# A change to a kernel

A Trainium2 kernel in raw Bass. Each change is traced through the code before it is run; then its result is given, and at the end why.

## The inputs

The reference program's inputs, by name, type and shape:

~~~text
x: float32 [16, 256, 256]
ctx_1024: float32 [16, 256, 256]
fside_BxSxS_0: float32 [16, 256, 256]
mask_Bx1x1xS2_ik0: int32 [16, 1, 1, 256]
mask_Bx16xSxS_bk1: bool [16, 16, 256, 256]
L0_attn_Wq: float32 [256, 256]
L0_attn_Wk: float32 [256, 256]
L0_attn_Wv: float32 [256, 256]
L0_attn_Wo: float32 [256, 256]
L0_xattn_Wq: float32 [256, 256]
L0_xattn_bq: float32 [256]
L0_xattn_Wk: float32 [256, 256]
L0_xattn_bk: float32 [256]
L0_xattn_Wv: float32 [256, 256]
L0_xattn_bv: float32 [256]
L0_xattn_Wo: float32 [256, 256]
L0_xattn_bo: float32 [256]
L0_ffn_w_router: float32 [256, 64]
L0_ffn_b_router: float32 [64]
L0_ffn_we_gate: float32 [64, 256, 128]
L0_ffn_we_up: float32 [64, 256, 128]
L0_ffn_we_down: float32 [64, 128, 256]
L0_ffn_ws_gate: float32 [256, 128]
L0_ffn_ws_up: float32 [256, 128]
L0_ffn_ws_down: float32 [128, 256]
L1_attn_Wq: float32 [256, 256]
L1_attn_bq: float32 [256]
L1_attn_Wk: float32 [256, 256]
L1_attn_bk: float32 [256]
L1_attn_Wv: float32 [256, 256]
L1_attn_bv: float32 [256]
L1_attn_Wo: float32 [256, 256]
L1_attn_bo: float32 [256]
L1_xattn_Wq: float32 [1024, 256]
L1_xattn_bq: float32 [1024]
L1_xattn_Wk: float32 [1024, 256]
L1_xattn_bk: float32 [1024]
L1_xattn_Wgk: float32 [1024, 256]
L1_xattn_bgk: float32 [1024]
L1_xattn_Wv: float32 [1024, 256]
L1_xattn_bv: float32 [1024]
L1_xattn_Wgv: float32 [1024, 256]
L1_xattn_bgv: float32 [1024]
L1_xattn_Wo: float32 [256, 1024]
L1_xattn_bo: float32 [256]
L1_ffn_gate_w: float32 [8, 256]
L1_ffn_w1: float32 [8, 1024, 256]
L1_ffn_w2: float32 [8, 256, 1024]
~~~

## The kernel

This version passes the check below. Parts that the changes do not touch are left out, as marked.

~~~python
from contextlib import ExitStack
import concourse.bass as bass
from concourse import mybir
F32 = mybir.dt.float32
BF16 = mybir.dt.bfloat16
F16 = mybir.dt.float16
F32R = mybir.dt.float32r
I32 = mybir.dt.int32
U32 = mybir.dt.uint32
U8 = mybir.dt.uint8
ACT = mybir.ActivationFunctionType
ALU = mybir.AluOpType
AX = mybir.AxisListType
P = 128
B, S, D = 16, 256, 256
H = 16
TT = S // P
DC = D // P
# ... lines 19 to 25 left out
PLAN_BLOCKS = {"L0_ffn": 160, "L1_ffn": 39}
# ... lines 27 to 46 left out
class KeyValues:
# ... lines 48 to 60 left out
    def sb(self, ctx, name, shape, dt=F32):
        return ctx.enter_context(self.nc.sbuf_tensor(f"{self.tag}_{name}", shape, dt))
    def sem(self, name):
        self.sems.append(self.nc.alloc_semaphore(name=f"{self.tag}_{name}"))
        return self.sems[-1]
# ... lines 66 to 114 left out
    def list_pool(self, pool, begun):
        def split_weight(i):
            pool.wait_ge(self.w_rounded, i + 1)
            pool.tensor_tensor(self.w_lo[i][:, :, :], self.stages[i], self.w_hi[i][:, :, :].bitcast(F32), ALU.subtract).then_inc(self.w_split, 1)
        def split_sources(j):
            pool.wait_ge(self.lx_rounded, j + 1)
            pool.tensor_tensor(self.lx_lo[j % 2][0][:, :, :], self.raws[j % 2][0], self.lx_hi[j % 2][0][:, :, :].bitcast(F32), ALU.subtract)
            pool.tensor_tensor(self.lx_lo[j % 2][1][:, :, :], self.raws[j % 2][1], self.lx_hi[j % 2][1][:, :, :].bitcast(F32), ALU.subtract).then_inc(self.lx_split, 1)
# ... lines 123 to 130 left out
    def list_scalar(self, act):
        act.sem_inc(self.lk_taken, self.RING)
        for r in range(self.RING):
            act.sem_inc(self.lk_kept[r], 16)
# ... lines 135 to 251 left out
    def scalar(self, act):
        act.sem_inc(self.k_taken, self.RING)
        for r in range(self.RING):
            act.sem_inc(self.k_kept[r], 16)
# ... lines 256 to 288 left out
    def begin_values(self, dve):
        dve.sem_inc(self.v_taken, self.RING)
        for r in range(self.RING):
            dve.sem_inc(self.v_kept[r], 16)
    def split_weight(self, dve, i):
        dve.wait_ge(self.w_rounded, i + 1)
        dve.tensor_tensor(self.w_lo[i][:, :, :], self.w[i - 2][:, :, :], self.w_hi[i][:, :, :].bitcast(F32), ALU.subtract).then_inc(self.w_split, 1)
    def split_sources(self, dve, i):
# ... lines 297 to 299 left out
        dve.tensor_tensor(self.x_lo[u][1][:, :, :], self.x[u][1][:, :, :], self.x_hi[u][1][:, :, :].bitcast(F32), ALU.subtract).then_inc(self.x_split, 1)
# ... lines 301 to 308 left out
def wide_attention_phase(nc, c, x_res, ident, ins, kv):
# ... lines 310 to 312 left out
    with ExitStack() as ctx:
        def sb(name, shape, dt=F32):
            return ctx.enter_context(nc.sbuf_tensor(f"{n_}_{name}", shape, dt))
        own_sems = []
        def sem(name):
            own_sems.append(nc.alloc_semaphore(name=f"{n_}_{name}"))
            return own_sems[-1]
        s_ps = [ctx.enter_context(nc.psum_tensor(f"{n_}_scores{i}", [P, 2, c.keys], F32)) for i in range(2)]
        t_ps = [ctx.enter_context(nc.psum_tensor(f"{n_}_turned{i}", [P, 512], F32)) for i in range(2)]
# ... lines 322 to 394 left out
        def exists(b):
            return not isinstance(b, int) or 0 <= b < B
# ... lines 397 to 410 left out
        with nc.Block() as block:
            @block.sync
            def _(sp):
# ... lines 414 to 425 left out
                def next_mask(b, s):
                    ahead, s_ahead = later(b, s, 2)
                    if exists(ahead):
                        sp.wait_ge(m_ready, ahead * NS + s_ahead + 1)
                        sp.sem_inc(mask_tick, 1)
# ... lines 431 to 440 left out
                def body(b, u):
                    for g in range(PAIRS):
                        next_mask(b, g * TT)
                        if exists(b + 1):
                            if not (isinstance(b, int) and b == -1 and g < KR):
                                sp.wait_ge(k_split, b * PAIRS + g + KR + 1)
                            if g == 0 and not (isinstance(b, int) and b == -1):
                                sp.wait_ge(a_ready[BANK[O7]], made(b, O7))
                                sp.sem_inc(values_tick, 1)
# ... lines 450 to 455 left out
            def _(pool):
                def rest_of_keys(b, g):
                    if exists(b):
                        pool.wait_ge(k_rounded, b * PAIRS + g + 1)
                        pool.tensor_tensor(kT[1][:, g % KR, :], k_raw[:, g % KR, :], kT[0][:, g % KR, :].bitcast(F32), ALU.subtract).then_inc(k_split, 1)
# ... lines 461 to 475 left out
                def body(b, u):
                    for s in range(NS):
                        if exists(b):
                            pool.wait_ge(r_ready, b * NS + s + 1)
                            pool.tensor_tensor(p[:, s % 4, :, :], p[:, s % 4, :, :], rsum[:, s % 2, :, None].to_broadcast([P, 2, c.keys]), ALU.mult).then_inc(n_ready, 1)
# ... lines 481 to 488 left out
            def _(dve):
                for k in range(2):
                    dve.sem_inc(a_free[k], 1)
# ... lines 492 to 519 left out
                def a_bank(b, use):
# ... lines 521 to 523 left out
                    dve.sem_inc(a_free[BANK[use]], 1)
# ... lines 525 to 535 left out
                def rest_of_rows(b):
# ... lines 537 to 539 left out
                    if rows is not None:
                        dve.tensor_tensor(zT[1][:, :, :], rows[:, :].rearrange("p (g q) -> p g q", q=S), zT[0][:, :, :].bitcast(F32), ALU.subtract).then_inc(a_free[BANK[Z]], 1)
                def rest_of_values(b, use, u):
# ... lines 543 to 545 left out
                    if rows is not None:
                        slot = y_slot(use, u)
                        dve.tensor_tensor(yT[1][:, slot, :], rows[:, 0:S], yT[0][:, slot, :].bitcast(F32), ALU.subtract).then_inc(a_free[BANK[use]], 1)
                def rest_of_query_weights():
                    dve.wait_ge(w_rounded, 1)
                    dve.scalar_tensor_tensor(wq[1][:, :, :], raw_wq, c.scale, wq[0][:, :, :].bitcast(F32), ALU.mult, ALU.subtract).then_inc(w_split, 1)
                def rest_of_output_weights():
                    dve.wait_ge(w_rounded, 2)
                    dve.tensor_tensor(wo[1][:, :, :], raw_wo, wo[0][:, :, :].bitcast(F32), ALU.subtract).then_inc(w_split, 1)
# ... lines 555 to 643 left out
            def _(pe):
# ... lines 645 to 673 left out
                def output_rows(step, u, t, first):
                    b = step + of(OUT)
                    if not exists(b):
                        if (t, first) == (0, 0):
                            pe.wait_ge(a_free[BANK[OUT]], emptied(step, OUT) - 1)
                            pe.sem_inc(a_ready[BANK[OUT]], 1)
# ... lines 680 to 693 left out
                def use_bank(step, use, u):
                    b = step + of(use)
                    k = BANK[use]
                    if not exists(b):
                        pe.wait_ge(a_free[k], emptied(step, use) - 1)
                        pe.sem_inc(a_ready[k], 1)
# ... lines 700 to 711 left out
                    if use == O0:
                        pe.wait_ge(v_in[u], b // 2 * 16 + 16 if isinstance(b, int) else (b - u) * 8 + 16)
# ... lines 714 to 745 left out
def narrow_attention_phase(nc, c, x_res, ident, ins, x_rest):
# ... lines 747 to 749 left out
    with ExitStack() as ctx:
        def sb(name, shape, dt=F32):
            return ctx.enter_context(nc.sbuf_tensor(f"{n}_{name}", shape, dt))
        own_sems = []
        def sem(name):
            own_sems.append(nc.alloc_semaphore(name=f"{n}_{name}"))
            return own_sems[-1]
        bank = [ctx.enter_context(nc.psum_tensor(f"{n}_bank{i}", [P, 512], F32)) for i in range(8)]
# ... lines 758 to 857 left out
        def exists(b):
            return not isinstance(b, int) or 0 <= b < B
# ... lines 860 to 872 left out
        def hold(eng, b, g):
            if exists(b) and c.held:
# ... lines 875 to 877 left out
                eng.sem_inc(hold_tick, 1)
                eng.affine_select(blocks, blocks, [[0, 2 * TT], [1, P]], ALU.is_ge, 0.0, base=0, channel_multiplier=-1).then_inc(p_held, 1)
        with nc.Block() as block:
# ... lines 881 to 895 left out
            def _(pool):
# ... lines 897 to 921 left out
                def key_bias(b):
                    if exists(b):
# ... lines 924 to 929 left out
                        pool.tensor_tensor(bkk[:, :, :], bk[:, None, :].to_broadcast([P, TT, D]), kept[:, :, None].to_broadcast([P, TT, D]), ALU.mult).then_inc(bkk_ready, 1)
                def split_weights():
                    for i, (key, w) in enumerate((("wq", wq), ("wk", wk), ("wv", wv), ("wo", wo))):
                        pool.wait_ge(w_rounded, i + 1)
                        pool.tensor_tensor(split[key][1][:, :, :], w[:, :, :], split[key][0][:, :, :].bitcast(F32), ALU.subtract).then_inc(w_split, 1)
                def split_source(b, u):
                    if exists(b):
                        pool.wait_ge(src_rounded, b + 1)
                        pool.tensor_tensor(src_of[u][1][:, :, :], srcT[u][:, :, :], src_of[u][0][:, :, :].bitcast(F32), ALU.subtract).then_inc(src_split, 1)
                def rope(b, raw, raw_ready, padded, padded_ready):
                    if exists(b):
# ... lines 941 to 946 left out
                        for t in range(TT):
                            for to, of in ((slice(0, half), slice(half, c.dk)), (slice(half, c.dk), slice(0, half))):
                                pool.tensor_tensor(s[:, t, :, to], r[:, t, :, of], sin[:, t, None, to].to_broadcast([P, H, half]), ALU.mult)
                            pool.tensor_tensor(m[:, t, :, :], r[:, t, :, :], cos[:, t, None, :].to_broadcast([P, H, c.dk]), ALU.mult)
# ... lines 951 to 976 left out
            def _(dve):
                for k in range(2):
                    dve.sem_inc(a_free[k], 1)
                dve.sem_inc(s_taken, FREE)
                dve.sem_inc(t_taken, FREE)
                def statistics(b):
                    if exists(b):
                        if x_rest and not (isinstance(b, int) and b < FIRST):
                            dve.wait_ge(x_rest, 16)
                        for t in range(TT):
                            dve.bn_stats(stats[:, t, :], x_res[:, bass.ds(b * TT + t, 1), :])
# ... lines 988 to 991 left out
                def normalise(b, u):
                    if exists(b):
                        dve.wait_ge(rstd_ready, b + 1)
                        for t in range(TT):
                            e = dve.tensor_scalar(z[u][:, t, :], x_res[:, bass.ds(b * TT + t, 1), :], mv[:, t, 0:1], rstd[:, t:t + 1], ALU.subtract, ALU.mult)
# ... lines 997 to 1000 left out
                if c.keymask:
                    dve.tensor_scalar(keep[:, :, :], mask_i[:, :, :], 0, None, ALU.not_equal)
                    dve.tensor_scalar(drop[:, :, :], mask_i[:, :, :], 0, MASKED / c.scale, ALU.is_equal, ALU.mult).then_inc(keep_ready, 1)
                dve.wait_ge(gp_set, 12 if c.keymask else 11)
                def maxima(b, g):
                    if exists(b):
                        for h in (2 * g, 2 * g + 1):
                            dve.wait_ge(s_full, b * H + h + 1)
                            scores = s_ps[SLOT[h]]
                            if c.causal:
                                dve.tensor_reduce(mp[:, 0, h, MAX:MAX + 1], scores[:, 0:P], AX.X, ALU.max, negate=True)
                                e = dve.tensor_reduce(mp[:, 1, h, MAX:MAX + 1], scores[:, P:3 * P], AX.X, ALU.max, negate=True)
                            else:
                                e = dve.tensor_reduce(mp[:, :, h, MAX], scores[:, :].rearrange("p (t k) -> p t k", k=S), AX.X, ALU.max, negate=True)
# ... lines 1015 to 1021 left out
                def a_bank(step, use):
# ... lines 1023 to 1025 left out
                    dve.sem_inc(a_free[use % 2], 1)
                def by_head(ap):
                    return ap.rearrange("p t (h d) -> p t h d", d=c.dk)
                def take_rows(step, use, bias, out, raw=None, raw_ready=None, padded_ready=None):
                    b = step + OF[use]
                    if raw is not None and exists(b) and not (isinstance(b, int) and b == 0):
# ... lines 1032 to 1044 left out
                def take_kept_keys(step):
# ... lines 1046 to 1052 left out
                    for t in range(TT):
                        e = dve.scalar_tensor_tensor(kp[:, t, :, 0:c.dk], by_head(rows)[:, t], kept[:, t:t + 1], by_head(bkk[:, :, :])[:, t], ALU.mult, ALU.add)
                    e.then_inc(a_free[K1 % 2], 1)
                def take_rest(step, use, pieces, rounded):
# ... lines 1057 to 1060 left out
                    if rows is not None:
                        dve.tensor_tensor(pieces[1][:, :, :], rows[:, :].rearrange("p (g q) -> p g q", q=S), pieces[0][:, :, :].bitcast(F32), ALU.subtract).then_inc(a_free[use % 2], 1)
                def divide(step):
# ... lines 1064 to 1070 left out
                    for t in range(TT):
                        dve.tensor_tensor(yn[:, t, :].rearrange("p (h d) -> p h d", d=c.dk), tiles[t][:, :, 0:c.dk],
                                          rsum[:, t, :, None].to_broadcast([P, H, c.dk]), ALU.mult).then_inc(a_free[(YT0, YT1)[t] % 2], 1)
# ... lines 1074 to 1110 left out
            def _(act):
# ... lines 1112 to 1116 left out
                def copy_out(step, use, dst):
# ... lines 1118 to 1120 left out
                    else:
                        act.sem_inc(a_free[use % 2], 1)
# ... lines 1123 to 1126 left out
                def round_source(b, u):
                    if exists(b):
                        act.wait_ge(src_in[u], src_count(b, u))
                        if not (isinstance(b, int) and b < 2):
# ... lines 1131 to 1156 left out
            def _(pe):
                def pair_of_heads(b, u, g):
# ... lines 1159 to 1175 left out
                    pe.sem_inc(tick, 1)
# ... lines 1177 to 1202 left out
                def use_bank(step, u, use):
                    b = step + OF[use]
                    k = use % 2
                    if not exists(b):
                        pe.wait_ge(a_free[k], emptied(step, use) - 1)
                        pe.sem_inc(a_ready[k], 1)
# ... lines 1209 to 1226 left out
                    if use == Q1 and isinstance(step, int) and step == -2:
                        pe.wait_ge(loaded, 16 * len(loads))
                        pe.wait_ge(gp_set, 12 if c.keymask else 11)
                    if use in (Q1, K1, V1):
                        pe.wait_ge(a_free[Z % 2], emptied(b - 2, Z))
                        if isinstance(b, int) and b == 0:
# ... lines 1233 to 1248 left out
                    if use == OUT:
                        if isinstance(b, int) and b == 0:
# ... lines 1251 to 1253 left out
                    if use in (Y0, Y1):
                        pe.sem_inc(tick, 1)
# ... lines 1256 to 1261 left out
                    elif use in (Q1, K1, V1, OUT):
# ... lines 1263 to 1271 left out
                    elif use in (Q2A, Q2B, K2A, K2B):
# ... lines 1273 to 1277 left out
                    elif use in (M0, M1):
# ... lines 1279 to 1282 left out
                    elif use in (Y0, Y1):
                        values = v[b % 2 if isinstance(b, int) else (u if use == Y0 else 1 - u)]
# ... lines 1285 to 1304 left out
def expert_phase(nc, layer, x_res, ident, ins, zs, ys, kv_task, out):
    moe0 = layer == "L0_ffn"
# ... lines 1307 to 1311 left out
    NF = F // P
    RB = S
    NB = PLAN_BLOCKS[layer]
    U = 5 if moe0 else 2
# ... lines 1316 to 1320 left out
    ROW = D if moe0 else D + E
    with ExitStack() as ctx:
        def sb(name, shape, dt=F32):
            return ctx.enter_context(nc.sbuf_tensor(f"{n}_{name}", shape, dt))
        own_sems = []
        def sem(name):
            own_sems.append(nc.alloc_semaphore(name=f"{n}_{name}"))
            return own_sems[-1]
        bank = [ctx.enter_context(nc.psum_tensor(f"{n}_bank{i}", [P, 512], F32)) for i in range(8)]
        t_ps, y_ps, h_ps = bank[0:2], bank[2:4], bank[4:8]
# ... lines 1331 to 1360 left out
        iota = rb("iota", [P, max(P, 2 * NB)], F16)
        token = rb("token", [P, TILES])
        filler = rb("filler", [P, 2 * NB])
# ... lines 1364 to 1422 left out
        with nc.Block() as block:
            @block.sync
            def _(sp):
                for dst, key in rloads:
                    sp.dma_start(dst[:], ins[key]).then_inc(loaded, 16)
                with sp.Fori(0, B // 2, 1) as pair:
                    for u in range(2):
                        sp.wait_ge(z_ready, pair * 2 + u + 1)
                        sp.dma_start(zs[:, 0:D].rearrange("(b t p) d -> b p t d", t=TT, p=P)[bass.ds(pair * 2 + u, 1)].rearrange("b p t d -> p (b t) d"), z[u][:, :, :]).then_inc(z_kept[u], 16)
# ... lines 1432 to 1436 left out
            def _(pool):
# ... lines 1438 to 1446 left out
                def shared_form(b):
                    pool.wait_ge(s_gated, b + 2)
                    pool.tensor_tensor(s_part[:, :], s_both[:, 0, :], s_sig[:, :], ALU.mult)
                    pool.drain()
                    pool.wait_ge(s_down, b + 1)
                    pool.tensor_tensor(s_hid[:, :], s_part[:, :], s_both[:, 1, :], ALU.mult).then_inc(s_formed, 1)
# ... lines 1453 to 1455 left out
                def weigh(b):
                    pool.wait_ge(chosen_ready, b + 1)
                    pool.tensor_tensor(gate[:, b * TT:(b + 1) * TT, :], chosen[b % 2][:, :, :], sc2[b % 2][:, :, :], ALU.mult).then_inc(sc_used, 1)
                def put(b):
                    pool.wait_ge(numbered, b + 1)
                    pool.tensor_tensor(place[:, b * TT:(b + 1) * TT, :], before_me[b % 2][:, :, :], chosen[b % 2][:, :, :], ALU.mult).then_inc(placed, 1)
# ... lines 1462 to 1473 left out
            def _(dve):
                dve.sem_inc(t_act, 1)
                dve.sem_inc(sc_used, 2)
                dve.sem_inc(placed, 2)
                if moe0:
                    for q in (s_gated, s_formed, s_down, s_taken, s_added):
                        dve.sem_inc(q, 1)
# ... lines 1481 to 1488 left out
                def normalise(seq):
# ... lines 1490 to 1493 left out
                    for t in range(TT):
                        e = dve.tensor_scalar(z[seq % 2][:, t, :], x_res[:, seq * TT + t, :], mv[:, t, 0:1], rstd[:, t:t + 1], ALU.subtract, ALU.mult)
# ... lines 1496 to 1507 left out
                def choose(b):
                    dve.wait_ge(sc_ready, b + 1)
                    if moe0:
# ... lines 1511 to 1522 left out
                        dve.tensor_tensor(msk[:, :, :].rearrange("p t (g e) -> p (t g) e", e=8), swb[:, :, :].rearrange("p t (g e) -> p (t g) e", e=8),
                                          left[:, :, :].rearrange("p t g -> p (t g)")[:, :, None].to_broadcast([P, TT * 8, 8]), ALU.mult)
# ... lines 1525 to 1554 left out
            def _(act):
# ... lines 1556 to 1567 left out
                def shared_take(b):
                    act.wait_ge(s_down, b + 2)
                    act.wait_ge(s_added, b + 1)
                    act.activation(s_y[:, :, :], y_ps[0][:, :].rearrange("p (t d) -> p t d", d=D), ACT.Copy).then_inc(s_taken, 1)
# ... lines 1572 to 1580 left out
            def _(pe):
# ... lines 1582 to 1602 left out
                def shared_down(b):
                    if moe0:
                        pe.wait_ge(s_formed, b + 2)
                        pe.wait_ge(s_taken, b + 1)
                        for t in range(TT):
                            e = pe.matmul(y_ps[0][:, t * D:(t + 1) * D], s_hid[:, t * P:(t + 1) * P], ws2[:, :], start=True, stop=True)
# ... lines 1609 to 1626 left out
        def sb(name, shape, dt=F32):
            return bctx.enter_context(nc.sbuf_tensor(f"{n}_{name}", shape, dt))
        NH, LISTED, RING = 2 * NB, TILES * K, 8
# ... lines 1630 to 1658 left out
        if moe0:
# ... lines 1660 to 1663 left out
            w2 = [w[:, DC * W1:].rearrange("p (f d) -> p f d", d=D) for w in w_all]
        else:
            w1 = [sb(f"w1_{i}", [P, DC, W1]) for i in range(U)]
            w2 = [sb(f"w2_{i}", [P, NF, D]) for i in range(U)]
        xin_flat = sb("xin", [P, U * TT * ROW])
        xin = [xin_flat[:, i * TT * ROW:(i + 1) * TT * ROW].rearrange("p (t d) -> p t d", d=ROW) for i in range(U)]
        PIECES = 1 if moe0 else 2
        TYPE = F32 if moe0 else F32R
        xT = [[sb(f"xT{i}_{p}", [P, DC, RB], TYPE) for p in range(PIECES)] for i in range(2)]
        hid = [[sb(f"hid{i}_{p}", [P, NF, RB], TYPE) for p in range(PIECES)] for i in range(2)]
        if not moe0:
            w1_of = [[sb(f"w1_{i}_{p}", [P, DC, W1], F32R) for p in range(2)] for i in range(2)]
            w2_of = [[sb(f"w2_{i}_{p}", [P, NF, D], F32R) for p in range(2)] for i in range(2)]
            w1_rounded = sem("w1_rounded")
# ... lines 1678 to 1686 stand in the diff
        if keys:
            by_chunk = "p (c n) -> p c n"
            keys.begin_list(bctx, bank[0:4], [xin_flat[:, 0:DC * keys.inner].rearrange(by_chunk, c=DC), w_flat[:, 0:DC * keys.inner].rearrange(by_chunk, c=DC)],
                            [[yo[0][:, :, :], yo[1][:, :, :]], [yo[2][:, :, :], yo[3][:, :, :]]])
        x_in = [sem(f"x_in{i}") for i in range(U)]
        w1_in = [sem(f"w1_in{i}") for i in range(WR if moe0 else U)]
        w2_in = [sem(f"w2_in{i}") for i in range(U)]
        y_out = [sem(f"y_out{i}") for i in range(U)]
# ... lines 1695 to 1701 left out
        TURNED0, XT0, H0, HID0, Y0, YO0 = U, 2, HP * U, HP * 2, U, 2
        GROUPS = (NB + G - 1) // G
# ... lines 1704 to 1706 left out
        def number_of(g, c):
            return g * G + c
        def round_of(g, c):
            return g * (G // U) + c // U
        def exists(g, c):
            return not isinstance(g, int) or 0 <= g * G + c < NB
        def owners(c):
            return 2 if moe0 and c % PART == PART - 1 else 1
        def row_block(g, c):
            if not moe0:
                return number_of(g, c)
# ... lines 1718 to 1723 left out
        def w_ring(c, h):
            return LOADS.index((c % G, h)) % WR if moe0 else c % U
# ... lines 1726 to 1728 left out
        def rows_of(rows, g, c):
            if isinstance(g, int):
                return rows[row_block(g, c) * RB:(row_block(g, c) + 1) * RB, :].rearrange("(p t) d -> p t d", t=TT)
            return rows.rearrange("(g p t) d -> g p t d", t=TT, p=P)[bass.ds(row_block(g, c), 1)].rearrange("g p t d -> p (g t) d")
        def expert(eng, g, c, h=0):
# ... lines 1734 to 1736 left out
            return eng.value_load(block_expert[0:1, bass.ds(at, 1)], min_val=0, max_val=E - 1)
# ... lines 1738 to 1746 left out
        with nc.Block() as block:
            @block.sync
            def _(sp):
                def load_w1(g, c):
                    if exists(g, c):
                        ex = expert(sp, g, c)
                        sp.wait_ge(w1_split, number_of(g, c) + 1)
                        sp.dma_start(w1[c % U][:, :, :], ins["w1"][bass.ds(ex, 1), :, :].rearrange("e p (c f) -> p (e c) f", c=DC)).then_inc(w1_in[c % U], 16)
# ... lines 1755 to 1761 stand in the diff
                    ex = expert(sp, g, c, h)
                    if not (isinstance(g, int) and g == 0 and i < WR):
                        freed = i - WR
                        earlier = number_of(g + freed // len(LOADS), LOADS[freed][0])
                        sp.wait_ge(y_ready, Y0 + earlier + 1)
                    sp.dma_start(w_all[i % WR], ins["w"][bass.ds(ex, 1), :, :].rearrange("e p f -> p (e f)")).then_inc(w1_in[i % WR], 16)
                def load_first():
# ... lines 1769 to 1772 left out
                    else:
                        for c in range(U):
                            load_w1(0, c)
                            load_w2(0, c)
                        load_w1(0, U)
# ... lines 1778 to 1781 left out
                def body(g, c):
                    load_w1(g, c + U + 1)
                    load_w2(g, c + U)
# ... lines 1785 to 1791 left out
                    over_blocks(sp, body)
            @block.gpsimd
            def _(pool):
                def fetch(j):
                    if j < NB:
                        pool.wait_ge(turned, j + 1)
                        if not moe0:
                            pool.wait_ge(own_taken, j + 1)
# ... lines 1800 to 1809 stand in the diff
                        if j == 0:
                            pool.wait_ge(out_begun, 16)
                            pool.wait_ge(list_ready, 2)
                        else:
                            pool.wait_ge(y_out[(j - 1) % U], 32 * ((j - 1) // U + 1))
# ... lines 1815 to 1822 stand in the diff
                if not moe0:
                    pool.wait_ge(gates_kept, 16)
                for j in range(4):
                    fetch(j)
# ... lines 1827 to 1833 stand in the diff
            def _(pe):
                def turn(g, c):
                    if exists(g, c):
                        pe.wait_ge(x_in[c % U], round_of(g, c) * 32 + 32)
                        pe.wait_ge(xT_ready, number_of(g, c) + 1)
                        for cc in range(DC):
                            for t in range(TT):
                                e = pe.transpose(t_ps[c % 2][:, cc * S + t * P:cc * S + (t + 1) * P], xin[c % U][:, t, cc * P:(cc + 1) * P], ident[:, :])
# ... lines 1842 to 1848 left out
                def hidden(g, c):
                    if exists(g, c):
                        j = number_of(g, c)
# ... lines 1852 to 1862 left out
                                w = [w1[w_ring(c, h)]] if moe0 else w1_of[c % 2]
                                for u in range(2):
                                    for cc in range(DC):
                                        rows = slice((2 * q + u) * P, (2 * q + u + 1) * P)
                                        e = product(out[:, u * RB + h * wide:u * RB + (h + 1) * wide], [p[:, cc, rows] for p in w],
                                                    [p[:, cc, h * wide:(h + 1) * wide] for p in xT[c % 2]], cc == 0, cc == DC - 1)
                            e.then_inc(h_ready, 1)
                def down(g, c):
# ... lines 1871 to 1877 stand in the diff
                            w = [w2[w_ring(c, t % owners(c))]] if moe0 else w2_of[c % 2]
                            for f in range(NF):
                                e = product(y_ps[c % 2][:, t * D:(t + 1) * D], [p[:, f, t * P:(t + 1) * P] for p in hid[c % 2]], [p[:, f, :] for p in w], f == 0, f == NF - 1)
                        e.then_inc(y_ready, 1)
                pe.wait_ge(owner_ready, 1)
                for i in range(2):
                    e = pe.matmul(h_ps[3][0:1, i * P:(i + 1) * P], owner[:, i:i + 1], ident[:, :], start=True, stop=True, skip_group_check=True)
                e.then_inc(owner_ps, 1)
# ... lines 1886 to 1902 left out
            def _(act):
                def copy_turned(g, c):
                    if exists(g, c):
                        j = number_of(g, c)
# ... lines 1907 to 1909 left out
                def activate(g, c):
                    if exists(g, c):
                        j = number_of(g, c)
# ... lines 1913 to 1921 left out
                def round_w1(g, c):
                    if exists(g, c) and not moe0:
                        j = number_of(g, c)
                        act.wait_ge(w1_in[c % U], round_of(g, c) * 16 + 16)
                        act.wait_ge(h_ready, j * HP + HP + H0 - 2 * HP)
                        act.activation(w1_of[c % 2][0][:, :, :], w1[c % U][:, :, :], ACT.Copy).then_inc(w1_rounded, 1)
                def round_w2(g, c):
                    if exists(g, c) and not moe0:
                        act.wait_ge(w2_in[c % U], round_of(g, c) * 16 + 16)
                        act.wait_ge(y_ready, Y0 - 2 + number_of(g, c) + 1)
                        act.activation(w2_of[c % 2][0][:, :, :], w2[c % U][:, :, :], ACT.Copy).then_inc(w2_rounded, 1)
# ... lines 1933 to 1946 left out
                def store(g, c):
                    if exists(g, c) and moe0:
                        act.wait_ge(yo_ready, YO0 + number_of(g, c) + 1)
                        act.dma_start(rows_of(ys, g, c), yo[c % U][:, :, :]).then_inc(y_out[c % U], 16)
# ... lines 1951 to 1956 left out
                over_blocks(act, body)
                if moe0:
                    for i in range(U):
                        act.wait_ge(y_out[i], 16 * ((NB - i + U - 1) // U))
            @block.vector
            def _(dve):
                for q, k in ((turned, TURNED0), (xT_ready, XT0), (h_ready, H0), (hid_ready, HID0), (y_ready, Y0), (yo_ready, YO0)):
# ... lines 1964 to 1970 stand in the diff
                    dve.drain()
                    dve.tensor_tensor(gate[:, :, :], gate[:, :, :], gmax[:, :, None].to_broadcast([P, TILES, E]), ALU.subtract).then_inc(centred, 1)
                dve.tensor_scalar(counted[:, 0, :], base[:, :], float(RB // 2 - 2 if moe0 else RB - 2), None, ALU.add)
                dve.tensor_scalar(counted[:, 1, :], base[:, :], float(RB - 2), None, ALU.add)
                dve.drain()
                dve.tensor_scalar(counted[:, :, :], counted[:, :, :], 8, None, ALU.logical_shift_right)
                dve.drain()
                dve.tensor_copy(blocks[:, :, :], counted[:, :, :])
                dve.drain()
                if moe0:
                    dve.tensor_tensor(blocks[:, 1, :], blocks[:, 1, :], blocks[:, 0, :], ALU.subtract)
# ... lines 1982 to 1989 left out
                dve.tensor_tensor(first_row[:, :], ends[:, 0, :], blocks[:, 0, :], ALU.subtract)
# ... lines 1991 to 1994 left out
                dve.tensor_scalar(first_row[:, :], first_row[:, :], float(RB), None, ALU.mult)
                dve.tensor_reduce(owner[:, 0:KINDS + 1], begun[:, 0:KINDS + 1, :], AX.X, ALU.add)
# ... lines 1997 to 2001 left out
                if moe0:
                    dve.tensor_scalar(paired[:, :], blocks[:, 0, :], float(RB), None, ALU.mult)
                    dve.tensor_scalar(jump[:, :], ends[:, 1, :], float(-P), float(NB * RB), ALU.mult, ALU.add)
                    dve.drain()
                    dve.tensor_tensor(jump[:, :], jump[:, :], paired[:, :], ALU.subtract)
                    dve.tensor_tensor(spot[:, :, :], place[:, :, :], paired[:, None, :].to_broadcast([P, TILES, E]), ALU.is_gt)
                    dve.drain()
                    dve.tensor_tensor(jump[:, :], jump[:, :], first_row[:, :], ALU.subtract)
                    dve.drain()
                    dve.tensor_tensor(spot[:, :, :], spot[:, :, :], jump[:, None, :].to_broadcast([P, TILES, E]), ALU.mult)
# ... lines 2012 to 2018 left out
                dve.scalar_tensor_tensor(place[:, :, :], place[:, :, :], 0.0, spot[:, :, :], ALU.is_gt, ALU.mult)
# ... lines 2020 to 2033 left out
                if not moe0:
                    dve.wait_ge(e_done, 1)
                    dve.scalar_tensor_tensor(gate[:, :, :], place[:, :, :], 0.0, gate[:, :, :], ALU.is_gt, ALU.mult)
                    dve.drain()
                    dve.tensor_reduce(gsum[:, :], gate[:, :, :], AX.X, ALU.add)
# ... lines 2039 to 2041 left out
                    dve.tensor_tensor(gate[:, :, :], gate[:, :, :], gsum[:, :, None].to_broadcast([P, TILES, E]), ALU.mult).then_inc(gates_ready, 1)
                for i, (tile, k) in enumerate(picks):
# ... lines 2044 to 2049 left out
                    dve.tensor_scalar(hot_high[:, i % RING, :], iota[:, 0:NH], high_f[:, tile, k:k + 1], token[:, tile:tile + 1], ALU.is_equal, ALU.mult).then_inc(high_made, 1)
# ... lines 2051 to 2053 left out
                dve.scalar_tensor_tensor(shift[:, :], summed[:, :], 0.0, summed[:, :], ALU.is_gt, ALU.subtract)
                dve.scalar_tensor_tensor(empty[:, :], summed[:, :], 0.0, filler[:, :], ALU.is_equal, ALU.mult)
                dve.drain()
                dve.scalar_tensor_tensor(listed[:, :], empty[:, :], float(MIDDLE), shift[:, :], ALU.add, ALU.subtract).then_inc(list_ready, 1)
# ... lines 2058 to 2065 left out
                else:
                    dve.tensor_scalar(away[:, :], summed[:, :], 0.0, float(2 * B * S), ALU.is_equal, ALU.mult)
                    dve.drain()
                    dve.scalar_tensor_tensor(dest[:, :], away[:, :], float(MIDDLE), shift[:, :], ALU.add, ALU.subtract).then_inc(list_ready, 1)
                def shares(tile, part):
                    to = slice(tile, tile + 1) if isinstance(tile, int) else bass.ds(tile, 1)
# ... lines 2072 to 2074 left out
                    elif part == 1:
                        dve.tensor_tensor(matched[:, :, :], match[:, :, :], gate[:, to, :].to_broadcast(shape), ALU.mult)
                    elif part == 2:
                        dve.tensor_reduce(share[:, to, :].rearrange("p a k -> p (a k)"), matched[:, :, :], AX.X, ALU.add)
                def form(g, c):
                    if exists(g, c):
                        j = number_of(g, c)
                        dve.wait_ge(sg_ready, j + 1)
                        dve.wait_ge(y_ready, Y0 - 2 + j + 1)
                        dve.tensor_tensor(hid[c % 2][0][:, 0, :], sg[c % 2][:, :], h_ps[c % 2][:, RB:2 * RB], ALU.mult).then_inc(hid_ready, 1)
                def take(g, c):
                    if not exists(g, c):
                        return
                    j = number_of(g, c)
                    dve.wait_ge(y_ready, Y0 + j + 1)
                    if not (isinstance(g, int) and g == 0 and c < U):
# ... lines 2091 to 2097 stand in the diff
                def take_gates(g, c):
# ... lines 2099 to 2109 stand in the diff
                        dve.tensor_tensor(xT[c % 2][1][:, :, :], t_ps[c % 2][:, :].rearrange("p (c q) -> p c q", q=S), xT[c % 2][0][:, :, :].bitcast(F32), ALU.subtract).then_inc(xT_ready, 1)
                def split_hidden(g, c):
                    if exists(g, c):
                        for q in range(HP):
                            dve.wait_ge(hid_rounded, number_of(g, c) * HP + q + 1)
                            dve.scalar_tensor_tensor(hid[c % 2][1][:, 2 * q:2 * q + 2, :], h_ps[q][:, :].rearrange("p (u r) -> p u r", u=2), 0.0,
                                                     hid[c % 2][0][:, 2 * q:2 * q + 2, :].bitcast(F32), ALU.max, ALU.subtract).then_inc(hid_ready, 1)
                if moe0:
# ... lines 2118 to 2127 left out
                def body(g, c):
                    if moe0:
                        form(g, c + 1)
                    else:
                        split_turned(g, c + 2)
                        split_hidden(g, c + 1)
                        split_w1(g, c + 3)
# ... lines 2135 to 2140 stand in the diff
                    body(g, c)
                    if moe0:
                        if c % PART < 3:
                            shares(g * PARTS + c // PART, c % PART)
                        dve.drain()
                assert not moe0 or GROUPS * PARTS == TILES
                over_blocks(dve, step)
        bctx.close()
        rctx.close()
        if moe0:
# ... lines 2151 to 2162 left out
            with nc.Block() as block:
# ... lines 2164 to 2176 left out
                def _(pool):
                    for i, (tile, k) in enumerate(order):
                        if i >= NG:
                            pool.wait_ge(b_used, i - NG + 1)
                        pool.indirect_dma_start(back[:, i % NG, :], None, ys, bass.IndirectOffsetOnAxis(ap=slots[:, tile, k:k + 1], axis=0)).then_inc(b_in[i % NG], 16)
                @block.vector
                def _(dve):
                    if keys:
                        keys.begin_values(dve)
                    dve.tensor_reduce(weight[:, :], share[:, :, :], AX.X, ALU.add)
# ... lines 2187 to 2191 left out
                    dve.scalar_tensor_tensor(share[:, :, :], share[:, :, :], 2.5, weight[:, :, None].to_broadcast([P, TILES, K]), ALU.mult, ALU.mult)
                    dve.drain()
                    for i, (tile, k) in enumerate(order):
# ... lines 2195 to 2204 left out
                        dve.scalar_tensor_tensor(x_res[:, tile, :], back[:, i % NG, :], share[:, tile, k:k + 1], x_res[:, tile, :], ALU.mult, ALU.add).then_inc(b_used, 1)
# ... lines 2206 to 2339 left out
~~~

## The check

Each version is built for the chip and then run in the instruction-level simulator with its race detector on. The run must end, and the outputs must be finite and agree with the reference within bounds. A version can fail by a data race, a semaphore race, a deadlock, NaN or inf, wrong values, a read of memory that it has not written, or a refusal by the build. The simulator fills memory that was never written with NaN and refuses most reads of bytes that still belong to an earlier tile. The race detector takes semaphore waits and drains, with what follows from them, as order. Queue order serves between TensorE's matmuls and transposes, except in the row-tile case below; on another engine it does not order a compute instruction's write after an earlier compute instruction's read, whatever the distance. It also counts as data races, when nothing orders them, two engines on one PSUM bank and 32-partition quadrant, reads included; two matmuls from different row tiles of one tiling mode into one bank and quadrant; and two Pool instructions in which different Q7 cores both read or both write the same 16 partitions, the cores being counted from each operand's start partition. A wait on an engine's compute instruction covers its earlier compute instructions. Most reads of SBUF or PSUM bytes last written under another tensor's name are refused, padding included.

## Change 1, to the kernel above

~~~diff
--- before.py
+++ after.py
@@ -1678,9 +1678,10 @@
             w2_rounded = sem("w2_rounded")
             w1_split = sem("w1_split")
             w2_split = sem("w2_split")
+            w2_begun = sem("w2_begun")
             xT_rounded = sem("xT_rounded")
             hid_rounded = sem("hid_rounded")
-            own = [sb(f"own{i}", [P, TT, 1]) for i in range(2)]
+            own = [sb(f"own{i}", [P, TT]) for i in range(2)]
             own_taken = sem("own_taken")
         sg = [sb(f"sg{i}", [P, RB]) for i in range(2)] if moe0 else None
         yo = [sb(f"yo{i}", [P, TT, D]) for i in range(U)]
@@ -1755,7 +1756,10 @@
                 def load_w2(g, c):
                     if exists(g, c):
                         ex = expert(sp, g, c)
-                        sp.wait_ge(w2_split, number_of(g, c) + 1)
+                        if isinstance(g, int) and g == 0 and U <= c < 2 * U:
+                            sp.wait_ge(w2_begun, c - U + 1)
+                        else:
+                            sp.wait_ge(w2_split, number_of(g, c) + 1)
                         sp.dma_start(w2[c % U][:, :, :], ins["w2"][bass.ds(ex, 1), :, :].rearrange("e p (f d) -> p (e f) d", d=D)).then_inc(w2_in[c % U], 16)
                 def load_both(g, i):
                     c, h = LOADS[i]
@@ -1800,10 +1804,10 @@
                         at = row_block(j // G, j % G)
                         for t in range(TT):
                             pool.indirect_dma_start(xin[j % U][:, t, :], None, zs, bass.IndirectOffsetOnAxis(ap=listed[:, 2 * at + t:2 * at + t + 1], axis=0)).then_inc(x_in[j % U], 16)
-                def split_w2(j):
-                    if j < NB and not moe0:
+                def split_first_w2(j):
+                    if not moe0:
                         pool.wait_ge(w2_rounded, j + 1)
-                        pool.tensor_tensor(w2_of[j % 2][1][:, :, :], w2[j % U][:, :, :], w2_of[j % 2][0][:, :, :].bitcast(F32), ALU.subtract).then_inc(w2_split, 1)
+                        pool.tensor_tensor(w2_of[j][1][:, :, :], w2[j][:, :, :], w2_of[j][0][:, :, :].bitcast(F32), ALU.subtract).then_inc(w2_begun, 1)
                 def add_rows(j):
                     if not moe0:
                         pool.wait_ge(yo_ready, YO0 + j + 1)
@@ -1815,8 +1819,8 @@
                         for t in range(TT):
                             pool.indirect_dma_start(out_rows, bass.IndirectOffsetOnAxis(ap=dest[:, 2 * j + t:2 * j + t + 1], axis=0), yo[j % U][:, t, :], None,
                                                     bounds_check=B * S - 1, oob_is_err=False, compute_op=ALU.add).then_inc(y_out[j % U], 16)
-                split_w2(0)
-                split_w2(1)
+                split_first_w2(0)
+                split_first_w2(1)
                 if keys:
                     keys.list_pool(pool, owner_taken)
                 pool.wait_ge(list_ready, 1)
@@ -1827,7 +1831,6 @@
                 for j in range(NB):
                     fetch(j + 4)
                     add_rows(j)
-                    split_w2(j + 2)
                 if not moe0:
                     pool.wait_ge(y_out[(NB - 1) % U], 32 * ((NB - 1) // U + 1))
             @block.tensor
@@ -1871,7 +1874,9 @@
                     if exists(g, c):
                         j = number_of(g, c)
                         pe.wait_ge(hid_ready, HID0 + j * HP + HP)
-                        if not moe0:
+                        if not moe0 and isinstance(g, int) and g == 0:
+                            pe.wait_ge(w2_begun, c + 1)
+                        elif not moe0:
                             pe.wait_ge(w2_split, 2 + j + 1)
                         pe.wait_ge(yo_ready, j + 1)
                         for t in range(TT):
@@ -1964,7 +1969,7 @@
                     dve.sem_inc(q, k)
                 if not moe0:
                     dve.sem_inc(w1_split, 2)
-                    dve.sem_inc(w2_split, 2)
+                    dve.sem_inc(w2_split, 4)
                     dve.sem_inc(own_taken, 2)
                 if not moe0:
                     dve.tensor_reduce(gmax[:, :], gate[:, :, :], AX.X, ALU.max)
@@ -2091,7 +2096,7 @@
                         dve.wait_ge(y_out[c % U], round_of(g, c) * (16 if moe0 else 32))
                     if not moe0:
                         for t in range(TT):
-                            e = dve.tensor_scalar(yo[c % U][:, t, :], y_ps[c % 2][:, t * D:(t + 1) * D], own[c % 2][:, t, :], None, ALU.mult)
+                            e = dve.tensor_scalar(yo[c % U][:, t, :], y_ps[c % 2][:, t * D:(t + 1) * D], own[c % 2][:, t:t + 1], None, ALU.mult)
                         e.then_inc(yo_ready, 1)
                         return
                     dve.tensor_copy(yo[c % U][:, :, :], y_ps[c % 2][:, :].rearrange("p (t d) -> p t d", d=D)).then_inc(yo_ready, 1)
@@ -2099,11 +2104,15 @@
                     if exists(g, c):
                         ex = expert(dve, g, c)
                         dve.drain()
-                        dve.tensor_copy(own[c % 2][:, :, :], xin[c % U][:, :, bass.ds(ex + D, 1)]).then_inc(own_taken, 1)
+                        dve.tensor_reduce(own[c % 2][:, :], xin[c % U][:, :, bass.ds(ex + D, 1)], AX.X, ALU.max).then_inc(own_taken, 1)
                 def split_w1(g, c):
                     if exists(g, c):
                         dve.wait_ge(w1_rounded, number_of(g, c) + 1)
                         dve.tensor_tensor(w1_of[c % 2][1][:, :, :], w1[c % U][:, :, :], w1_of[c % 2][0][:, :, :].bitcast(F32), ALU.subtract).then_inc(w1_split, 1)
+                def split_w2(g, c):
+                    if exists(g, c):
+                        dve.wait_ge(w2_rounded, number_of(g, c) + 1)
+                        dve.tensor_tensor(w2_of[c % 2][1][:, :, :], w2[c % U][:, :, :], w2_of[c % 2][0][:, :, :].bitcast(F32), ALU.subtract).then_inc(w2_split, 1)
                 def split_turned(g, c):
                     if exists(g, c):
                         dve.wait_ge(xT_rounded, number_of(g, c) + 1)
@@ -2135,6 +2144,7 @@
                     take(g, c)
                     if not moe0:
                         take_gates(g, c + 2)
+                        split_w2(g, c + 2)
                 if keys:
                     dve.wait_ge(keys.lx_split, keys.QUADS)
                 def step(g, c):
~~~

### Trace

1. The diff in order, for the `not moe0` phase (`U = 2`, `NB = 39`).
- New semaphore `w2_begun`; `own` goes from `[P, TT, 1]` to `[P, TT]`.
- SP `load_w2`: blocks 2 and 3 of an integer group 0 wait on `w2_begun`, all others on `w2_split`.
- Pool: `split_first_w2(j)` handles only blocks 0 and 1 and increments `w2_begun`. The split in the main loop goes away.
- PE `down`: an integer group 0 waits for `w2_begun >= c + 1`, the others for `w2_split >= 2 + j + 1`.
- DVE: the `w2_split` seed goes from 2 to 4, `take` indexes `own[c % 2][:, t:t + 1]`, and `take_gates` uses `tensor_reduce` with max. A new `split_w2(g, c + 2)` closes the body.

2. New operands. `own` holds 2 elements per partition, as before. The reduce reads `xin[c % U][:, :, bass.ds(ex + D, 1)]`, shape [128, 2, 1], and reduces the last axis to [128, 2]. A max over one element is that element. `own[..][:, t:t + 1]` is a [P, 1] fp32 pointer scalar. Input and output are SBUF fp32. The DVE split has the operand form of `split_w1`: fp32 minus a bitcast rounded piece, into F32R. These operands are legal.

3. Is `own` overwritten while `take` still reads it? `take(j)` reads `own[j % 2]`, and then `take_gates(j + 2)` writes that slot. `dve.drain()` stands between them. For the read after the write, the drain in `take_gates(j + 3)` comes before `take(j + 2)`. For the last block, 38, no later gate drain exists. However, `take(38)` waits for `y_ready`, which follows `down(38)`, which waits for `hid_ready` from `split_hidden(38)`. That is a DVE instruction issued after `take_gates(38)`, and a wait on it covers the earlier ones. Ordered by `dve.wait_ge(y_ready, Y0 + j + 1)`.

4. `w2_split` values. Seed 4; the DVE splits blocks 2, 3, ..., so after block j the count is 4 + (j − 1) = j + 3. PE for block j asks for `2 + j + 1` = j + 3: exact for j ≥ 2. SP for block j ≥ 4 asks for j + 1, the count after block j − 2, the former holder of slot j % 2. Block 4 asks 5, reached after block 2; block 38 asks 39, reached after block 36. Blocks 0 and 1 ask 1 and 2, which the seed meets, and their slots are empty.

5. `w2_begun` values. Pool brings it to 1 and 2. SP's block 2 asks 1 and block 3 asks 2: exact. PE's blocks 0 and 1 ask 1 and 2: exact. Question: can `down` reach c ≥ 2 with integer g = 0? Its condition has no bound on c, and c = 2 would ask 3, which never comes. That depends on `G` for this layer. `round_of` needs `U` to divide `G`, and the `c % 2` slots need an even `G`; both allow G = 2, but also 4. The line that sets `G` is left out. With G = 2 the group-0 condition covers exactly blocks 0 and 1, as `c + 1` presupposes.

6. The upper bound in `U <= c < 2 * U` does not decide that. With G = 2 the body passes c + U = 2, 3 and the bound is idle; with G = 4 it would matter. The condition also needs the first group to be listed with integer g = 0, since a register group 0 would take the seeded branch too early. `over_blocks` is left out. `take` tests `isinstance(g, int) and g == 0 and c < U`, which fits a first group unrolled with integers.

7. Does the DVE overwrite `w2_of[c % 2][1]` while PE reads it? Before `split_w2(j + 2)`, the same DVE body ran `take(j)`, which waits for `y_ready` at 2 + j + 1, so `down(j)` has ended. ACT's rounding of the other piece waits for `Y0 - 2 + number_of(g, c) + 1` = j + 3 for block j + 2, the same event. The Pool writes of blocks 0 and 1 precede `down(0)` and `down(1)` by `w2_begun`, so the DVE's blocks 2 and 3 follow them. No race on the pieces.

8. The source slots. The DVE reads `w2[c % U]` after `w2_rounded` reaches the block number plus one; ACT raised that after waiting for `w2_in`. So the load has landed in full: the Trainium skill's DMA page says that only the full increment of 16 means so. SP's overwrite waits for the split, and the split follows ACT's read. For block 2 the chain is ACT round 0, Pool split 0, `w2_begun` = 1, load.

9. Can the longer DVE body close a cycle? DVE body 0 ends waiting for `w2_rounded >= 3`, which is ACT's block 2. ACT needs load 2 and `down(0)`. Load 2 needs `w2_begun >= 1` and, ahead of it on SP, `load_w1` of block 3: `w1_split >= 4`, the seed 2 plus splits of blocks 0 and 1, both earlier than body 0's split of block 3. `down(0)` needs Pool's split and `hid_ready`, not the split of block 2.
In a middle trip, j = 20: the DVE waits for ACT's block 22. That needs `down(20)`, already awaited by `take(20)`, and load 22, which needs the DVE's split of block 20 from body 18. At the end `exists` stops blocks 39 and above. ACT's body order is left out. If it rounds block j + 2 in body j, it asks nothing of DVE body j + 1.

10. Removed Pool waits. The loop's `w2_rounded` wait only protected the split that left with it. `fetch` keeps `turned` and `own_taken`, and `add_rows` keeps `yo_ready`. The two initial splits stay where they were, ahead of `pool.wait_ge(list_ready, 1)`.

11. Semaphore races. `w2_split` is now raised by the DVE alone, seed first; `w2_begun` by Pool alone. No wait can be met by a different engine's increment.

12. Weighing. No printed line gives a certain failure, and the printed counts match block by block. The riskiest new access is the DVE's write of `w2_of[c % 2][1]` against PE's reads, closed by `dve.wait_ge(y_ready, Y0 + j + 1)` in `take`. What remains is `down`'s unbounded group-0 condition: a group of more than two blocks would make PE wait for `w2_begun >= 3` for ever, a deadlock. The forecast is a pass with G = 2, with deadlock as the main alternative.

Verdict before the run: it passes the check (chance of passing: 64 in 100).

### Result

The version passed the check. It also gave the right result on a Trainium2 chip.

## Why change 1 passed

A near version failed with a semaphore race:

~~~text
SemaphoreRace: DVE (I-29986) increments semaphore 153:L1_ffn_w2_split from 4 to 5 and is not ordered after SP (I-30628)'s wait for it >= 4, which can be met by Pool (I-27510) (incremented it to 4) and also by this update: on hardware the wait may pass after either.
~~~

From that version to this one:

~~~diff
--- before.py
+++ after.py
@@ -1679,4 +1679,5 @@
             w1_split = sem("w1_split")
             w2_split = sem("w2_split")
+            w2_begun = sem("w2_begun")
             xT_rounded = sem("xT_rounded")
             hid_rounded = sem("hid_rounded")
@@ -1756,5 +1757,8 @@
                     if exists(g, c):
                         ex = expert(sp, g, c)
-                        sp.wait_ge(w2_split, number_of(g, c) + 1)
+                        if isinstance(g, int) and g == 0 and U <= c < 2 * U:
+                            sp.wait_ge(w2_begun, c - U + 1)
+                        else:
+                            sp.wait_ge(w2_split, number_of(g, c) + 1)
                         sp.dma_start(w2[c % U][:, :, :], ins["w2"][bass.ds(ex, 1), :, :].rearrange("e p (f d) -> p (e f) d", d=D)).then_inc(w2_in[c % U], 16)
                 def load_both(g, i):
@@ -1804,5 +1808,5 @@
                     if not moe0:
                         pool.wait_ge(w2_rounded, j + 1)
-                        pool.tensor_tensor(w2_of[j][1][:, :, :], w2[j][:, :, :], w2_of[j][0][:, :, :].bitcast(F32), ALU.subtract).then_inc(w2_split, 1)
+                        pool.tensor_tensor(w2_of[j][1][:, :, :], w2[j][:, :, :], w2_of[j][0][:, :, :].bitcast(F32), ALU.subtract).then_inc(w2_begun, 1)
                 def add_rows(j):
                     if not moe0:
@@ -1871,5 +1875,7 @@
                         j = number_of(g, c)
                         pe.wait_ge(hid_ready, HID0 + j * HP + HP)
-                        if not moe0:
+                        if not moe0 and isinstance(g, int) and g == 0:
+                            pe.wait_ge(w2_begun, c + 1)
+                        elif not moe0:
                             pe.wait_ge(w2_split, 2 + j + 1)
                         pe.wait_ge(yo_ready, j + 1)
@@ -1964,5 +1970,5 @@
                 if not moe0:
                     dve.sem_inc(w1_split, 2)
-                    dve.sem_inc(w2_split, 2)
+                    dve.sem_inc(w2_split, 4)
                     dve.sem_inc(own_taken, 2)
                 if not moe0:
~~~

The riskiest point is who may satisfy SP's wait before it reloads a `w2` slot.

In the near version the seed was 2. Pool's splits of blocks 0 and 1 raised `w2_split` to 3 and 4, and the DVE's split of block 2 raised it to 5. SP's wait for `>= 4`, `number_of(g, c) + 1` for block 3, was meant for Pool's split of block 1. No printed wait orders that split before the DVE's split of block 2, and by the message the DVE's increment is not ordered after SP's wait either, so the DVE's increment could supply the 4. SP could then load block 3 into `w2[1]` while Pool still reads it. PE's wait for block 1, `2 + j + 1` = 4, had the same weakness.

Of the two semaphores, Pool now raises only `w2_begun`, and `sp.wait_ge(w2_begun, c - U + 1)` asks 1 and 2 for blocks 2 and 3. PE asks `c + 1` for blocks 0 and 1. The seed `dve.sem_inc(w2_split, 4)` is 2 higher, for the two missing counts, so after block j the DVE has raised `w2_split` to j + 3: PE's demand for block j, and SP's for block j + 2.

In the kernel before the change, Pool alone made every `w2` split, in one sequence. The deciding rule, that an increment which a wait did not count, but which could meet it in place of one that it counted, must be ordered after that wait or after the increments it counted, is the one the message applies; the engines' lack of mutual order comes from the Trainium skill. The near version on a chip: not run.

The trace in hindsight. The forecast was right. Steps 4, 5 and 11 decided it: the two counters were recounted, and each was found to have one incrementing engine; unordered increments from two engines on one counter were the near version's fault. Step 11 is brief and does not show how a shared counter would fail. Steps 5 and 6 rested on `G` and `over_blocks`, both left out, and step 9 on ACT's body order. The pass shows that the feared wait for `w2_begun >= 3` is never reached; the chip's right result adds a run there.

To carry over. When part of a semaphore's increments moves to another engine, check for each wait whether the new engine's increment can meet it before the old engine's; if so, order the new increment after the wait or after the increments it counted, or give each engine its own semaphore and recount seeds and thresholds.
